# A change to a kernel

A Trainium2 kernel in raw Bass. Each change is traced through the code before it is run; then its result is given, and at the end why.

## The inputs

From the reference program:

~~~python
kernel_name = 'mk_seq_postln_d1_jaxref_r8_5fa99a'
_drawn_inputs = setup_inputs
def setup_inputs(seed: int=0):
    np.random.seed(seed)
    _w = jnp.asarray
    def _L0_attn_setup():
        import jax, jax.numpy as jnp
        import numpy as np
        from jax import lax
        D_MODEL, D_STATE, D_CONV, EXPAND = (128, 16, 4, 2)
        D_INNER = EXPAND * D_MODEL
        B, L = (2, 256)
        key = jax.random.key(seed)
        ks = jax.random.split(key, 8)
        s_in = 1.0 / np.sqrt(D_MODEL)
        s_xp = 1.0 / np.sqrt(D_INNER)
        x = jax.random.normal(ks[0], (B, L, D_MODEL), dtype=jnp.float32)
        W_in = jax.random.uniform(ks[1], (2 * D_INNER, D_MODEL), minval=-s_in, maxval=s_in)
        conv_w = jax.random.uniform(ks[2], (D_INNER, 1, D_CONV), minval=-0.5, maxval=0.5)
        conv_b = jax.random.uniform(ks[3], (D_INNER,), minval=-0.5, maxval=0.5)
        W_xproj = jax.random.uniform(ks[4], (1 + 2 * D_STATE, D_INNER), minval=-s_xp, maxval=s_xp)
        W_dt = jax.random.uniform(ks[5], (D_INNER, 1), minval=-1.0, maxval=1.0)
        b_dt = jax.random.uniform(ks[6], (D_INNER,), minval=-1.0, maxval=1.0)
        A_log = jnp.log(jnp.broadcast_to(jnp.arange(1, D_STATE + 1, dtype=jnp.float32), (D_INNER, D_STATE)))
        D = jnp.ones((D_INNER,), dtype=jnp.float32)
        W_out = jax.random.uniform(ks[7], (D_MODEL, D_INNER), minval=-s_xp, maxval=s_xp)
        return {'x': x, 'W_in': W_in, 'conv_w': conv_w, 'conv_b': conv_b, 'W_xproj': W_xproj, 'W_dt': W_dt, 'b_dt': b_dt, 'A_log': A_log, 'D': D, 'W_out': W_out}
    _L0_attn_in = _L0_attn_setup()
    def _L0_ffn_setup():
        import jax, jax.numpy as jnp
        import numpy as np
        D_MODEL = 128
        HIDDEN = 512
        N_EXPERTS = 8
        TOP_K = 2
        key = jax.random.key(seed)
        k_x, k_r, k_w1, k_w2 = jax.random.split(key, 4)
        x = jax.random.normal(k_x, (2, 128, D_MODEL), dtype=jnp.float32)
        Wr = jax.random.normal(k_r, (D_MODEL, N_EXPERTS), dtype=jnp.float32) * 0.02
        W1 = jax.random.normal(k_w1, (N_EXPERTS, D_MODEL, HIDDEN), dtype=jnp.float32) * 0.02
        W2 = jax.random.normal(k_w2, (N_EXPERTS, HIDDEN, D_MODEL), dtype=jnp.float32) * 0.02
        return {'x': x, 'Wr': Wr, 'W1': W1, 'W2': W2}
    _L0_ffn_in = _L0_ffn_setup()
    _d = {'L0_attn_x': _L0_attn_in['x'], 'L0_attn_W_in': _L0_attn_in['W_in'], 'L0_attn_conv_w': _L0_attn_in['conv_w'], 'L0_attn_conv_b': _L0_attn_in['conv_b'], 'L0_attn_W_xproj': _L0_attn_in['W_xproj'], 'L0_attn_W_dt': _L0_attn_in['W_dt'], 'L0_attn_b_dt': _L0_attn_in['b_dt'], 'L0_attn_A_log': _L0_attn_in['A_log'], 'L0_attn_D': _L0_attn_in['D'], 'L0_attn_W_out': _L0_attn_in['W_out'], 'L0_ffn_Wr': _L0_ffn_in['Wr'], 'L0_ffn_W1': _L0_ffn_in['W1'], 'L0_ffn_W2': _L0_ffn_in['W2']}
    _x0 = _d['L0_attn_x']
    _d['L0_attn_x'] = jax.random.normal(jax.random.fold_in(jax.random.key(seed), 1), (8, 512, 128), dtype=_x0.dtype)
    del _x0
    return _d
def setup_inputs(seed=0):
    import zlib
    import numpy as np
    out = dict(_drawn_inputs(seed))
    spreads = {'L0_attn_D': (1.0, 0.6)}
    factors = {'L0_attn_W_xproj': 8.0, 'L0_attn_W_dt': 8.0, 'L0_attn_b_dt': 8.0, 'L0_attn_A_log': 8.0}
    for name, (base, spread) in spreads.items():
        noise = np.random.default_rng([zlib.crc32(name.encode()), seed]).standard_normal(out[name].shape)
        drawn = base * np.exp(spread * noise) if base else spread * noise
        out[name] = jnp.asarray(drawn.astype(out[name].dtype))
    for name, factor in factors.items():
        out[name] = (out[name] * factor).astype(out[name].dtype)
    return out
~~~

## The kernel

This version passes the check below. Parts that the changes do not touch are left out, as marked.

~~~python
import concourse.bass as bass
from concourse import mybir
from contextlib import ExitStack
F32 = mybir.dt.float32
BF16 = mybir.dt.bfloat16
ALU = mybir.AluOpType
ACT = mybir.ActivationFunctionType
P = 128
B, L, DM = 8, 512, 128
DI, NS, KC = 256, 16, 4
NH = DI // P
TT = L // P
NT = B * TT
EPS = 1e-5
NE, HID = 8, 512
HC = HID // P
RING = 8
NSL = -(-(NT + NE - 1) // RING) * RING
STAGE = 4
XW = DM + 2
NTOK = NT * P
GT = 4
NG = NT // GT
LOG_PQ = [(1.0093576036046876, 1.1060657414085027), (-0.08225355201896584, 3.257478545131043),
          (-1.42473938465796, 2.7021118179052617), (-2.321691391327299, 0.43240818485899907)]
LOG_C = 0.005232626352594947
class Batch:
    def __init__(self, pair, base):
        self.pair, self.base = pair, base
        self.n = 2 * pair + base
        self.turn = pair + base // 2
        self.par = base % 2
        self.first = isinstance(pair, int) and self.n == 0
    def step(self, d):
        return Batch(self.pair, self.base + d)
    def unit(self, s):
        return self.n * NS + s
class Tile:
    def __init__(self, ring, base):
        self.n = RING * ring + base
        self.const = isinstance(self.n, int)
        self.k, self.turn = base % RING, ring + base // RING
        self.s = base % STAGE
        self.sturn = RING // STAGE * ring + base // STAGE
def wait(eng, sem, value):
    if isinstance(value, int) and value <= 0:
        return
    eng.wait_ge(sem, value)
def build(nc, x, xT, winN, winzT, conv_w, conv_b, wxT, w_dt, b_dt, a_log, d_skip, woutT, wr, w1, w2, out):
    ctx = ExitStack()
    with ctx:
        def sb(name, shape, dt=F32):
            return ctx.enter_context(nc.sbuf_tensor(name, shape, dt))
        def pb(name, shape, dt=F32):
            return ctx.enter_context(nc.psum_tensor(name, shape, dt))
        def sem(name):
            return ctx.enter_context(nc.semaphore(name))
# ... lines 58 to 65 left out
        A = sb("A", [P, NH, NS])
# ... lines 67 to 73 left out
        pick = sb("pick", [96, 2 * NS, P], BF16)
# ... lines 75 to 79 left out
        xc = sb("xc", [P, 2, NH, L])
# ... lines 81 to 85 left out
        delta = sb("delta", [P, 2, NH, L])
        u = sb("u", [P, 2, NH, L])
        parts = sb("parts", [96, 2, L], BF16)
# ... lines 89 to 97 left out
        NB4 = 4
        da = sb("da", [P, NB4, NH, L])
        hs = sb("hs", [P, NB4, NH, L])
# ... lines 101 to 115 left out
        XS = TT * XW
# ... lines 117 to 146 left out
        ve2 = sb("ve2", [P, STAGE])
        rs2 = sb("rs2", [P, STAGE])
        num = sb("num", [P, STAGE], mybir.dt.uint32)
        toki = sb("toki", [P, NT], mybir.dt.int32)
        ones_f = sb("ones_f", [P, NE])
        trif = sb("trif", [P, P])
        iot = sb("iot", [P, NT, NE], mybir.dt.int32)
        tnoi = sb("tnoi", [1, NSL, NE], mybir.dt.int32)
        c_d = nc.dram_tensor("C_rows", (2, NS, L), F32, kind="Internal").ap()
        xs_d = nc.dram_tensor("sorted_tokens", (NSL * P, XW), F32, kind="Internal").ap()
        BU = [pb(f"BU{i}", [P, NH, L]) for i in range(2)]
        CB = pb("CB", [P, L])
        Y = pb("Y", [P, NH, L])
        PJ = pb("PJ", [P, L])
        s_w = sem("weights_in")
        s_id = sem("ident_made")
        s_pick = sem("pick_made")
        s_rows = sem("rows_made")
        s_diag = sem("diag_made")
        s_prep = sem("dve_prep")
        s_wcp = sem("wconv_product")
        s_wcc = sem("wconv_copied")
        s_A = sem("A_made")
        s_xT = [sem(f"xT_in{i}") for i in range(2)]
        s_xt = [sem(f"xtok_in{i}") for i in range(2)]
# ... lines 172 to 178 left out
        s_lg = sem("log_steps")
        s_dl = sem("delta_ready")
        s_u = sem("u_ready")
        s_bc = sem("bc_ready")
        s_hi = sem("bc_high")
# ... lines 184 to 188 left out
        s_sz = sem("silu_z_ready")
        s_B = sem("B_spread")
        s_cr = sem("C_rows_ready")
        s_cd = sem("C_rows_in_dram")
        s_C = [sem(f"C_spread{i}") for i in range(NB4)]
        s_a = sem("decay_ready")
        s_ub = sem("ub_ready")
        s_h = sem("h_ready")
        s_hc = sem("hc_ready")
        s_y = sem("y_summed")
# ... lines 199 to 243 left out
        def sequences(eng, body, last):
            body(Batch(0, 0))
            with eng.Fori(0, (B - 2) // 2) as pair:
                body(Batch(pair, 1))
                body(Batch(pair, 2))
            last(Batch(0, B - 1))
        def sorted_tiles(eng, step):
            for i in range(RING):
                step(lambda d, i=i: Tile(0, i + d))
            with eng.Fori(1, NSL // RING - 1) as ring:
                for i in range(RING):
                    step(lambda d, i=i: Tile(ring, i + d))
            for i in range(RING):
                step(lambda d, i=i: Tile(NSL // RING - 1, i + d))
        @block.sync
        def _(sp):
# ... lines 260 to 267 left out
            sp.dma_start(xs_d.rearrange("(j p) c -> p j c", p=P),
                         zero[:, :].unsqueeze(1).to_broadcast([P, NSL, XW])).then_inc(s_zf, 16)
            def load_tokens(b):
                sp.dma_start(xtok[:, b.par, :, :], x[:, bass.ds(b.n * TT, TT), :]).then_inc(s_xt[b.par], 16)
            def c_out(b):
                sp.wait_ge(s_cr, b.n + 1)
                sp.dma_start(c_d[b.par], crow[NS:2 * NS, b.par, :]).then_inc(s_cd, 16)
            def spread_c(b, s):
                if s == 0:
                    sp.wait_ge(s_cd, 16 * (b.n + 1))
                if s % 2 == 1:
                    wait(sp, s_hc, b.unit(s) - NB4 + 2)
                sp.dma_start(csb[:, s % NB4, :],
                             c_d[b.par, s:s + 1, :].to_broadcast([P, L])).then_inc(s_C[s % NB4], 16)
            load_tokens(Batch(0, 0))
            c_out(Batch(0, 0))
            def body(b):
                for s in range(NS):
                    if s == 12 and not b.first:
                        sp.wait_ge(s_oa, b.n)
                    spread_c(b, s)
                    if s == 12:
                        load_tokens(b.step(1))
                    if s == 14:
                        c_out(b.step(1))
            def last_body(b):
                for s in range(NS):
                    spread_c(b, s)
            sequences(sp, body, last_body)
            sp.wait_ge(s_hc, B * NS)
            sp.dma_start(w1_sb.rearrange("p (e h) -> p e h", e=NE), w1).then_inc(s_we, 16)
            sp.wait_ge(s_y, B * NS * NH)
            sp.dma_start(w2_sb.rearrange("p (e k c) -> p e k c", e=NE, k=HC), w2).then_inc(s_we, 16)
            def load_tile(j):
                wait(sp, s_r2, j.n - RING + 1)
                wait(sp, s_num, j.n - RING + 1)
                sp.dma_start(xs_sb[:, j.k, :], xs_d[bass.ds(j.n * P, P), :]).then_inc(s_xs[j.k], 16)
# ... lines 305 to 307 left out
            def step(tile):
                j = tile(RING)
                if not j.const or j.n < NSL:
                    load_tile(j)
            sorted_tiles(sp, step)
        @block.tensor
        def _(pe):
# ... lines 315 to 324 left out
            def conv(b, h, taps=range(KC)):
# ... lines 326 to 334 left out
                for k in taps:
                    last = nc.tensor.matmul(PJ[:, :], wconv[:, h, k, :], xflat[:, bass.ds(b.n * XS + k, L)],
                                            start=(k == 0), stop=(k == KC - 1))
                if KC - 1 in taps:
                    last.then_inc(s_conv, 1)
            def dt(b):
                pe.wait_ge(s_xc, b.n + 1)
                for h in range(NH):
                    last = nc.tensor.matmul(PJ[:, :], wdtb[:, h, :], xc[:, b.par, h, :],
                                            start=(h == 0), stop=(h == NH - 1))
                last.then_inc(s_dt, 1)
            def bc(b):
                pe.wait_ge(s_dtu, 4 * (b.n + 1))
                for h in range(NH):
                    last = nc.tensor.matmul(PJ[0:96, :], wbc[:, h, :, :].rearrange("p a s -> p (a s)"),
                                            xc[:, b.par, h, :], start=(h == 0), stop=(h == NH - 1))
                last.then_inc(s_bc, 1)
            def z(b, h):
                if h == 0:
                    pe.wait_ge(s_rest, b.n + 1)
                    pe.wait_ge(s_cr, b.n + 1)
                    wait(pe, s_oa, b.n - 1)
                else:
                    pe.wait_ge(s_zr, 2 * b.n + 1)
                nc.tensor.matmul(PJ[:, :], winz[:, h * P:(h + 1) * P], xflat[:, bass.ds(b.n * XS + KC - 1, L)],
                                 start=True, stop=True).then_inc(s_z, 1)
            def out_proj(b, after_rest, tiles=range(TT)):
                if 0 in tiles:
                    pe.wait_ge(s_yg, b.n + 1)
                if after_rest:
                    pe.wait_ge(s_rest, b.n + 3)
                    pe.wait_ge(s_cr, b.n + 3)
                for j in tiles:
                    for h in range(NH):
                        last = nc.tensor.matmul(PJ[:, j * P:(j + 1) * P], yg[:, h, j * P:(j + 1) * P],
                                                wout[:, h, :], start=(h == 0), stop=(h == NH - 1))
                if TT - 1 in tiles:
                    last.then_inc(s_o, 1)
            def spread_b(b, s, h):
                m = NH * b.unit(s) + h
                if s == 0 and h == 0:
                    pe.wait_ge(s_lo, b.n + 1)
                wait(pe, s_h, m - 3)
                nc.tensor.matmul(BU[s % 2][:, h, :], pick[:, s, :], parts[:, b.par, :],
                                 start=True, stop=True).then_inc(s_B, 1)
            def y_sum(b, s, h):
                n = b.unit(s)
                if s == 0:
                    wait(pe, s_y2, 0 if b.first else 2 * b.n + h - 1)
                pe.wait_ge(s_hc, n + 1)
                nc.tensor.matmul(Y[:, h, :], ident[:, :], hc[:, s % NB4, h, :],
                                 start=(s == 0), stop=(s == NS - 1)).then_inc(s_y, 1)
            pe.wait_ge(s_pick, 1)
            pe.wait_ge(s_prep, 3)
            first = Batch(0, 0)
            conv(first, 0)
            conv(first, 1)
            dt(first)
            bc(first)
            z(first, 0)
            z(first, 1)
            YLAG = 4
            def half_slot(b, s, h, more):
                spread_b(b, s, h)
                if s >= YLAG:
                    y_sum(b, s - YLAG, h)
                elif not b.first:
                    y_sum(b.step(-1), s - YLAG + NS, h)
            def body(b):
                nb = b.step(1)
                for s in range(NS):
                    for h in range(NH):
                        half_slot(b, s, h, True)
                        if s in (0, 1):
                            conv(nb, 0, [2 * s + h])
                        if s in (3, 4):
                            conv(nb, 1, [2 * (s - 3) + h])
                        if s == 6 and h == 1:
                            dt(nb)
                        if s == 8 and h == 1:
                            bc(nb)
                        if s in (11, 12) and not b.first:
                            out_proj(b.step(-1), s == 11 and h == 0, [2 * (s - 11) + h])
                        if s == 13 and h == 1:
                            z(nb, 0)
                        if s == 15 and h == 1:
                            z(nb, 1)
            def last_body(b):
                for s in range(NS):
                    for h in range(NH):
                        half_slot(b, s, h, False)
                        if s in (6, 7):
                            if s == 6 and h == 0:
                                pe.wait_ge(s_zr, 2 * B)
                            out_proj(b.step(-1), False, [2 * (s - 6) + h])
                for s in range(NS - YLAG, NS):
                    for h in range(NH):
                        y_sum(b, s, h)
                pe.wait_ge(s_h, B * NS * NH)
                pe.wait_ge(s_tri, 6)
                for g in range(NG - 1):
                    turn_tokens(g)
                    if g:
                        logits(g - 1)
                logits(NG - 2)
                pe.wait_ge(s_oa, B - 1)
                out_proj(b, False)
            def turn_tokens(g):
                pe.wait_ge(s_x1, GT * (g + 1))
                wait(pe, s_xTc, g - 1)
                for i in range(GT):
                    last = nc.tensor.transpose(BU[0][:, g % 2, i * P:(i + 1) * P], x1[:, g * GT + i, 0:DM], ident[:, :])
                last.then_inc(s_xTp, 1)
            def logits(g):
                pe.wait_ge(s_xTc, g + 1)
                for i in range(GT):
                    t = g * GT + i
                    last = nc.tensor.matmul(CB[:, t * NE:(t + 1) * NE], x1T[:, g % 2, i * P:(i + 1) * P],
                                            wr_sb[:, :], start=True, stop=True)
                last.then_inc(s_lo8, 1)
# ... lines 455 to 459 left out
            hot_all = hotb[:, :, :].rearrange("p e i -> p (e i)")
            nc.tensor.matmul(Y[:, 0, 0:NE * NT], tri[:, :], hot_all, start=True, stop=True).then_inc(s_rank, 1)
            nc.tensor.matmul(Y[:, 1, 0:NE * NT], ones[:, :], hot_all, start=True, stop=True).then_inc(s_rank, 1)
            def tile_in(j):
                pe.wait_ge(s_xs[j.k], 16 * (j.turn + 1))
                wait(pe, s_txc, j.n)
                nc.tensor.transpose(CB[:, 0:P], xs_sb[:, j.k, 0:DM], ident[:, :]).then_inc(s_tx, 1)
            def expert(j):
                return pe.value_load(exps[0:1, bass.ds(j.n, 1)], min_val=0, max_val=NE - 1)
            def up(j):
                e = expert(j)
                pe.wait_ge(s_txc, j.n + 1)
                wait(pe, s_ge, j.n - 1)
                nc.tensor.matmul(BU[0][:, j.k % 2, :], xsT[:, j.s, :], w1_sb[:, bass.ds(e * HID, HID)],
                                 start=True, stop=True).then_inc(s_m1, 1)
            def turn_hidden(j):
                pe.wait_ge(s_ge, j.n + 1)
                wait(pe, s_thc, j.n - 1)
                for c in range(HC):
                    last = nc.tensor.transpose(BU[1][:, j.k % 2, c * P:(c + 1) * P], hid[:, j.s, c * P:(c + 1) * P],
                                               ident[:, :])
                last.then_inc(s_th, 1)
            def down(j):
                e = expert(j)
                pe.wait_ge(s_thc, j.n + 1)
                wait(pe, s_r2, j.n - 1)
                for c in range(HC):
                    last = nc.tensor.matmul(Y[:, j.k % 2, 0:DM], hidT[:, j.s, c * P:(c + 1) * P],
                                            w2_sb[:, bass.ds(e * (HC * DM) + c * DM, DM)],
                                            start=(c == 0), stop=(c == HC - 1))
                last.then_inc(s_m2, 1)
            def step(tile):
                j = tile(0)
                if not j.const or j.n + 2 < NSL:
                    tile_in(tile(2))
                if not j.const or j.n + 1 < NSL:
                    up(tile(1))
                turn_hidden(j)
                if not j.const or j.n >= 1:
                    down(tile(-1))
# ... lines 500 to 505 left out
            down(Tile(0, NSL - 1))
        @block.scalar
        def _(act):
            act.wait_ge(s_w, 176)
            nc.scalar.activation(A[:, :, :], alog[:, :, :], ACT.Exp).then_inc(s_A, 1)
            act.wait_ge(s_A, 1)
            nc.scalar.mul(A[:, :, :], A[:, :, :], -1.0).then_inc(s_A, 1)
            for h in range(NH):
                act.wait_ge(s_wcp, h + 1)
                nc.scalar.copy(wconv[:, h, :, :].rearrange("p k d -> p (k d)"), PJ[:, :]).then_inc(s_wcc, 1)
            act.wait_ge(s_A, 2)
            act.wait_ge(s_prep, 3)
            def copy_conv(b, h):
                act.wait_ge(s_conv, 2 * b.n + h + 1)
                nc.scalar.activation(cx[:, h, :], PJ[:, :], ACT.Identity, bias=cb[:, h:h + 1]).then_inc(s_cx, 1)
            def silu_x(b):
                act.wait_ge(s_cx, 2 * b.n + 2)
                wait(act, s_y2, 2 * (b.n - 1))
                nc.scalar.activation(xc[:, b.par, :, :], cx[:, :, :], ACT.Silu).then_inc(s_xc, 1)
            def silu_z(b):
                act.wait_ge(s_zr, 2 * b.n + 2)
                wait(act, s_yg, b.n - 1)
                nc.scalar.activation(sz[:, b.par, :, :], zraw[:, :, :], ACT.Silu).then_inc(s_sz, 1)
            def softplus_in(b):
                act.wait_ge(s_dt, b.n + 1)
                wait(act, s_dl, b.n)
                for h in range(NH):
                    nc.scalar.activation(ex[:, h, :], PJ[:, :], ACT.Abs, scale=wdt[:, h:h + 1],
                                         bias=bdt[:, h:h + 1]).then_inc(s_dtu, 1)
                    nc.scalar.activation(relu[:, h, :], PJ[:, :], ACT.Relu, scale=wdt[:, h:h + 1],
                                         bias=bdt[:, h:h + 1]).then_inc(s_dtu, 1)
            def softplus_exp(b):
                act.wait_ge(s_dtu, 4 * (b.n + 1))
                nc.scalar.activation(ex[:, :, :], ex[:, :, :], ACT.Exp, scale=-1.0).then_inc(s_e, 1)
            def square(b, i):
                act.wait_ge(s_e, b.n + 1)
                nc.scalar.activation(sq[:, i, :, :], ex[:, :, :], ACT.Square, bias=logp[:, i:i + 1]).then_inc(s_sq, 1)
            def bc_high(b):
                act.wait_ge(s_bc, b.n + 1)
                wait(act, s_B, (b.n - 1) * NS * NH)
                nc.scalar.copy(parts[:, b.par, :], PJ[0:96, :]).then_inc(s_hi, 1)
            def bc_mid(b):
                act.wait_ge(s_rest, b.n + 1)
                nc.scalar.copy(parts[32:64, b.par, :], rest[32:64, :]).then_inc(s_mid, 1)
                wait(act, s_lo, b.n)
                nc.scalar.copy(mid[64:96, :], rest[64:96, :]).then_inc(s_mid, 1)
            def copy_z(b, h):
                act.wait_ge(s_z, 2 * b.n + h + 1)
                wait(act, s_sz, b.n)
                nc.scalar.copy(zraw[:, h, :], PJ[:, :]).then_inc(s_zr, 1)
            def decay(b, s):
                n = b.unit(s)
                if s == 0:
                    act.wait_ge(s_dl, b.n + 1)
                for h in range(NH):
                    wait(act, s_h, NH * (n - NB4) + h + 1)
                    nc.scalar.activation(da[:, s % NB4, h, :], delta[:, b.par, h, :], ACT.Exp,
                                         scale=A[:, h, s:s + 1]).then_inc(s_a, 1)
            def c_rows(b):
                act.wait_ge(s_bc, b.n + 1)
                for i in range(NB4):
                    wait(act, s_C[i], 16 * (NS // NB4) * (b.n - 1))
                nc.scalar.copy(crow[:, b.par, :], PJ[0:2 * NS, :]).then_inc(s_cr, 1)
            first = Batch(0, 0)
            copy_conv(first, 0)
            copy_conv(first, 1)
            silu_x(first)
            softplus_in(first)
            softplus_exp(first)
# ... lines 575 to 581 left out
            def body(b):
                nb = b.step(1)
                for s in range(NS):
                    decay(b, s)
                    if s == 1 and not b.first:
                        copy_z(b, 1)
                    if s == 4:
                        copy_conv(nb, 0)
                    if s == 7:
                        copy_conv(nb, 1)
                        silu_z(b)
                        silu_x(nb)
                    if s == 9:
                        softplus_in(nb)
                    if s == 10:
                        softplus_exp(nb)
                        square(nb, 0)
                    if s == 11:
                        square(nb, 1)
                        square(nb, 2)
                        bc_high(nb)
                        c_rows(nb)
                    if s == 12:
                        square(nb, 3)
                    if s == 13:
                        bc_mid(nb)
                    if s == 15:
                        copy_z(nb, 0)
            def last_body(b):
                for s in range(NS):
                    decay(b, s)
                    if s == 1:
                        copy_z(b, 1)
                    if s == 4:
                        silu_z(b)
            sequences(act, body, last_body)
            for g in range(NG):
                act.wait_ge(s_xTp, g + 1)
                wait(act, s_lo8, g - 1)
                nc.scalar.copy(x1T[:, g % 2, :], BU[0][:, g % 2, :]).then_inc(s_xTc, 1)
            act.wait_ge(s_dd, 1)
            nc.scalar.activation(wtop[:, :], m2[:, :], ACT.Exp).then_inc(s_ed, 1)
            def copy_tile(j):
                act.wait_ge(s_tx, j.n + 1)
                wait(act, s_m1, j.n - STAGE + 1)
                nc.scalar.copy(xsT[:, j.s, :], CB[:, 0:P]).then_inc(s_txc, 1)
            def gelu(j):
                act.wait_ge(s_m1, j.n + 1)
                wait(act, s_th, j.n - STAGE + 1)
                nc.scalar.activation(hid[:, j.s, :], BU[0][:, j.k % 2, :], ACT.Gelu).then_inc(s_ge, 1)
            def step(tile):
                j = tile(0)
                if not j.const or j.n + 2 < NSL:
                    copy_tile(tile(2))
                if not j.const or j.n + 1 < NSL:
                    gelu(tile(1))
# ... lines 638 to 642 left out
        def _(dve):
            dve.wait_ge(s_w, 176)
            dve.wait_ge(s_id, 2)
            for h in range(NH):
                for k in range(KC):
                    nc.vector.tensor_scalar(diagw[:, h, k, :], ident[:, :], cw[:, h, k:k + 1], None,
                                            ALU.mult).then_inc(s_diag, 1)
            dve.wait_ge(s_iot, 5)
            nc.vector.memset(ones[:, :], 1.0).then_inc(s_tri, 1)
# ... lines 652 to 654 left out
            nc.vector.tensor_copy(tno[:, :, :], tnoi[:, :, :]).then_inc(s_tri, 1)
            nc.vector.memset(ones_f[:, :], 1.0).then_inc(s_tri, 1)
            nc.vector.memset(carry[:, :, :], 1.0).then_inc(s_carry, 1)
            dve.wait_ge(s_carry, 1)
            nc.vector.memset(carry[:, :, 0:1], 0.0).then_inc(s_tri, 1)
            for i, (p, _) in enumerate(LOG_PQ):
                nc.vector.memset(logp[:, i:i + 1], p)
            nc.vector.memset(xTs[:, :, 0:KC - 1], 0.0).then_inc(s_prep, 1)
            for i in range(3):
                last = nc.vector.tensor_copy(wbc[:, :, i, :], wx[:, :, 1:])
            last.then_inc(s_prep, 1)
            nc.vector.tensor_copy(wdtb[:, :, :], wx[:, :, 0:1].to_broadcast([P, NH, P])).then_inc(s_prep, 1)
            dve.wait_ge(s_rows, 5)
            nc.vector.tensor_copy(pick[:, :, :], rows[0:96, :].unsqueeze(2).to_broadcast([96, 2 * NS, P])).then_inc(s_pick, 1)
            def bc_rest(b):
                dve.wait_ge(s_hi, b.n + 1)
                dve.wait_ge(s_cr, b.n + 1)
                wait(dve, s_mid, 2 * b.n)
                nc.vector.tensor_tensor(rest[:, :], PJ[0:96, :], parts[:, b.par, :], ALU.subtract).then_inc(s_rest, 1)
            def bc_low(b):
                dve.wait_ge(s_mid, 2 * b.n + 2)
                nc.vector.tensor_tensor(parts[64:96, b.par, :], rest[64:96, :], mid[64:96, :],
                                        ALU.subtract).then_inc(s_lo, 1)
            def log_step(b, i):
                dve.wait_ge(s_sq, 4 * b.n + i + 1)
                if i:
                    dve.wait_ge(s_lg, 4 * b.n + i)
                before = ex[:, :, :] if i == 0 else sq[:, i - 1, :, :]
                nc.vector.scalar_tensor_tensor(sq[:, i, :, :], sq[:, i, :, :], LOG_PQ[i][1], before,
                                               ALU.add, ALU.mult).then_inc(s_lg, 1)
            def make_delta(b):
                dve.wait_ge(s_lg, 4 * b.n + 4)
                wait(dve, s_a, (b.n - 1) * NS * NH)
                nc.vector.scalar_tensor_tensor(delta[:, b.par, :, :], sq[:, 3, :, :], LOG_C, relu[:, :, :],
                                               ALU.mult, ALU.add).then_inc(s_dl, 1)
            def make_ub(b, s, h):
                if s == 0 and h == 0:
                    dve.wait_ge(s_u, b.n + 1)
                dve.wait_ge(s_B, NH * b.unit(s) + h + 1)
                nc.vector.tensor_tensor(BU[s % 2][:, h, :], BU[s % 2][:, h, :], u[:, b.par, h, :],
                                        ALU.mult).then_inc(s_ub, 1)
            def scan(b, s, h):
                n = b.unit(s)
                dve.wait_ge(s_ub, NH * n + h + 1)
                dve.wait_ge(s_a, NH * n + h + 1)
                if h == 0:
                    wait(dve, s_hc, n - NB4 + 1)
                nc.vector.tensor_tensor_scan(hs[:, s % NB4, h, :], da[:, s % NB4, h, :], BU[s % 2][:, h, :],
                                             0.0, ALU.mult, ALU.add).then_inc(s_h, 1)
            def unit(b, s, more):
                make_ub(b, s, 1)
                scan(b, s, 0)
                if s + 1 < NS:
                    make_ub(b, s + 1, 0)
                elif more:
                    make_ub(b.step(1), 0, 0)
                scan(b, s, 1)
            def add_skip(b):
                wait(dve, s_yg, b.n)
                for h in range(NH):
                    dve.wait_ge(s_y, ((b.n + 1) * NS - 1) * NH + h + 1)
                    nc.vector.scalar_tensor_tensor(y2[:, h, :], xc[:, b.par, h, :], dsk[:, h:h + 1], Y[:, h, :],
                                                   ALU.mult, ALU.add).then_inc(s_y2, 1)
            def add_residual(b):
                dve.wait_ge(s_o, b.n + 1)
                dve.wait_ge(s_xt[b.par], 16 * (b.turn + 1))
                wait(dve, s_x1, TT * b.n)
                nc.vector.tensor_tensor(rs[:, :, :].rearrange("p j c -> p (j c)"), PJ[:, :],
                                        xtok[:, b.par, :, :].rearrange("p j c -> p (j c)"),
                                        ALU.add).then_inc(s_oa, 1)
            def stats(b):
                dve.wait_ge(s_oa, b.n + 1)
                for j in range(TT):
                    nc.vector.bn_stats(st[:, j, :], rs[:, j, :]).then_inc(s_st, 1)
            def mean_var(b):
                wait(dve, s_rstd, b.n)
                dve.wait_ge(s_st, TT * (b.n + 1))
                nc.vector.memset(vare[:, :], EPS).then_inc(s_ve, 1)
                for j in range(TT):
                    nc.vector.bn_aggr(mv[:, j, :], st[:, j, :]).then_inc(s_mv, 1)
                dve.wait_ge(s_mv, TT * (b.n + 1))
                dve.wait_ge(s_ve, 2 * b.n + 1)
                nc.vector.tensor_tensor(vare[:, :], mv[:, :, 1], vare[:, :], ALU.add).then_inc(s_ve, 1)
            def normalize(b):
                dve.wait_ge(s_rstd, b.n + 1)
                for j in range(TT):
                    nc.vector.tensor_scalar(x1[:, bass.ds(b.n * TT + j, 1), 0:DM].rearrange("p a c -> p (a c)"),
                                            rs[:, j, :], mv[:, j, 0:1], rstd[:, j:j + 1],
                                            ALU.subtract, ALU.mult).then_inc(s_x1, 1)
            first = Batch(0, 0)
            for i in range(4):
                log_step(first, i)
            make_delta(first)
            bc_rest(first)
            bc_low(first)
            make_ub(first, 0, 0)
            def body(b):
                nb = b.step(1)
                post = not b.first
                for s in range(NS):
                    unit(b, s, True)
                    if s == 2 and post:
                        add_skip(b.step(-1))
                    if 8 <= s < 12:
                        log_step(nb, s - 8)
                    if s == 9:
                        bc_rest(nb)
                    if s == 11:
                        bc_low(nb)
                    if s == 12:
                        make_delta(nb)
                    if s == 11 and post:
                        add_residual(b.step(-1))
                    if s == 12 and post:
                        stats(b.step(-1))
                    if s == 13 and post:
                        mean_var(b.step(-1))
                    if s == 15 and post:
                        normalize(b.step(-1))
            def last_body(b):
                for s in range(NS):
                    unit(b, s, False)
                    if s == 2:
                        add_skip(b.step(-1))
                    if s == 8:
                        add_residual(b.step(-1))
                    if s == 9:
                        stats(b.step(-1))
                    if s == 10:
                        mean_var(b.step(-1))
                    if s == 12:
                        normalize(b.step(-1))
                add_skip(b)
                add_residual(b)
                stats(b)
                mean_var(b)
                normalize(b)
            sequences(dve, body, last_body)
            steps = [0]
            def link(ins):
                steps[0] += 1
                ins.then_inc(s_rt, 1)
                dve.wait_ge(s_rt, steps[0])
            def per_tile(a):
                return a.unsqueeze(2).to_broadcast([P, NT, NE])
            AX = mybir.AxisListType.X
            nc.vector.tensor_copy(x1[:, :, DM + 1:DM + 2], toki[:, :].unsqueeze(2)).then_inc(s_tok, 1)
            dve.wait_ge(s_lo8, NG)
            dve.wait_ge(s_tri, 6)
# ... lines 804 to 836 left out
            link(nc.vector.tensor_scalar(wtop[:, :], wtop[:, :], 1.0, None, ALU.add))
            nc.vector.reciprocal(x1[:, :, DM:DM + 1], wtop[:, :].unsqueeze(2)).then_inc(s_wt, 1)
            def copy_hidden(j):
                dve.wait_ge(s_th, j.n + 1)
                wait(dve, s_m2, j.n - STAGE + 1)
                nc.vector.tensor_copy(hidT[:, j.s, :], BU[1][:, j.k % 2, :]).then_inc(s_thc, 1)
            def add_expert(j):
                dve.wait_ge(s_m2, j.n + 1)
                wait(dve, s_out[j.s], 16 * j.sturn)
                nc.vector.scalar_tensor_tensor(res[:, j.s, :], Y[:, j.k % 2, 0:DM], xs_sb[:, j.k, DM:DM + 1],
                                               xs_sb[:, j.k, 0:DM], ALU.mult, ALU.add).then_inc(s_r2, 1)
            def stats2(j):
                dve.wait_ge(s_r2, j.n + 1)
                nc.vector.bn_stats(st2[:, j.s, :], res[:, j.s, :]).then_inc(s_st2, 1)
                dve.wait_ge(s_st2, j.n + 1)
                nc.vector.tensor_copy(num[:, j.s:j.s + 1], xs_sb[:, j.k, DM + 1:DM + 2]).then_inc(s_num, 1)
                nc.vector.bn_aggr(mv2[:, j.s, :], st2[:, j.s, :]).then_inc(s_mv2, 1)
            def variance2(j):
                dve.wait_ge(s_mv2, j.n + 1)
                wait(dve, s_pw, j.n - STAGE + 1)
                nc.vector.tensor_scalar(ve2[:, j.s:j.s + 1], mv2[:, j.s, 1:2], EPS, None, ALU.add).then_inc(s_ve2, 1)
            def final_norm(j):
                dve.wait_ge(s_pw, j.n + 1)
                nc.vector.tensor_scalar(res[:, j.s, :], res[:, j.s, :], mv2[:, j.s, 0:1], rs2[:, j.s:j.s + 1],
                                        ALU.subtract, ALU.mult).then_inc(s_fin, 1)
            def step(tile):
                j = tile(0)
                if not j.const or j.n + 1 < NSL:
                    copy_hidden(tile(1))
                add_expert(j)
                if not j.const or j.n >= 2:
                    final_norm(tile(-2))
                stats2(j)
                variance2(j)
# ... lines 871 to 873 left out
            final_norm(Tile(0, NSL - 1))
        @block.gpsimd
        def _(pool):
            nc.gpsimd.memset(ident[:, :], 0.0).then_inc(s_id, 1)
            pool.wait_ge(s_id, 1)
            nc.gpsimd.affine_select(out=ident[:, :], in_=ident[:, :], compare_op=ALU.not_equal, fill=1.0, base=0,
                                    pattern=[[-1, P]], channel_multiplier=1).then_inc(s_id, 1)
            nc.gpsimd.memset(half_neg[:, :], -0.5).then_inc(s_rows, 1)
            nc.gpsimd.memset(rows[:, :], 0.0).then_inc(s_rows, 1)
            for i in range(3):
                pool.wait_ge(s_rows, i + 2)
                nc.gpsimd.affine_select(out=rows[:, :], in_=rows[:, :], compare_op=ALU.not_equal, fill=1.0,
                                        base=-2 * NS * i, pattern=[[-1, 2 * NS]],
                                        channel_multiplier=1).then_inc(s_rows, 1)
            nc.gpsimd.memset(zero[:, :], 0.0).then_inc(s_zc, 1)
            pool.wait_ge(s_zc, 1)
            nc.gpsimd.memset(zero[:, DM + 1:DM + 2], float(NTOK)).then_inc(s_zs, 1)
            nc.gpsimd.iota(iot[:, :, :], pattern=[[0, NT], [-1, NE]], base=NE, channel_multiplier=0).then_inc(s_iot, 1)
            nc.gpsimd.memset(trif[:, :], 1.0).then_inc(s_iot, 1)
            pool.wait_ge(s_iot, 2)
            nc.gpsimd.affine_select(out=trif[:, :], in_=trif[:, :], compare_op=ALU.is_gt, fill=0.0, base=0,
                                    pattern=[[1, P]], channel_multiplier=-1).then_inc(s_iot, 1)
            pool.wait_ge(s_iot, 3)
            nc.gpsimd.iota(tnoi[:, :, :], pattern=[[1, NSL], [0, NE]], base=0, channel_multiplier=0).then_inc(s_iot, 1)
            nc.gpsimd.iota(toki[:, :], pattern=[[P, NT]], base=0, channel_multiplier=1).then_inc(s_iot, 1)
            pool.wait_ge(s_iot, 5)
            def times_c(b, s):
                n = b.unit(s)
                pool.wait_ge(s_h, NH * (n + 1))
                pool.wait_ge(s_C[s % NB4], 16 * (NS // NB4 * b.n + s // NB4 + 1))
                wait(pool, s_y, NH * (n - NB4 + 1))
                nc.gpsimd.tensor_tensor(hc[:, s % NB4, :, :], hs[:, s % NB4, :, :],
                                        csb[:, s % NB4, :].unsqueeze(1).to_broadcast([P, NH, L]),
                                        ALU.mult).then_inc(s_hc, 1)
            def make_u(b):
                pool.wait_ge(s_dl, b.n + 1)
                wait(pool, s_ub, NH * NS * (b.n - 1))
                nc.gpsimd.tensor_tensor(u[:, b.par, :, :], delta[:, b.par, :, :], xc[:, b.par, :, :],
                                        ALU.mult).then_inc(s_u, 1)
            def gate(b):
                pool.wait_ge(s_y2, 2 * (b.n + 1))
                pool.wait_ge(s_sz, b.n + 1)
                wait(pool, s_o, b.n)
                nc.gpsimd.tensor_tensor(yg[:, :, :], y2[:, :, :], sz[:, b.par, :, :], ALU.mult).then_inc(s_yg, 1)
            def norm(b):
                wait(pool, s_x1, TT * b.n)
                pool.wait_ge(s_ve, 2 * b.n + 2)
                nc.gpsimd.tensor_tensor(rstd[:, :], vare[:, :], half_neg[:, :], ALU.pow).then_inc(s_rstd, 1)
            make_u(Batch(0, 0))
            def body(b):
                post = not b.first
                for s in range(NS):
                    times_c(b, s)
                    if s == 3 and post:
                        gate(b.step(-1))
                    if s == 12:
                        make_u(b.step(1))
                    if s == 13 and post:
                        norm(b.step(-1))
            def last_body(b):
                for s in range(NS):
                    times_c(b, s)
                    if s == 3:
                        gate(b.step(-1))
                    if s == 11:
                        norm(b.step(-1))
                gate(b)
                norm(b)
            sequences(pool, body, last_body)
            pool.wait_ge(s_slot, 1)
            pool.wait_ge(s_wt, 1)
            pool.wait_ge(s_tok, 1)
            pool.wait_ge(s_zf, 16)
            pool.wait_ge(s_x1, NT)
            for t in range(NT):
                nc.gpsimd.indirect_dma_start(xs_d, bass.IndirectOffsetOnAxis(ap=slot[:, t:t + 1], axis=0),
                                             x1[:, t, :], None).then_inc(s_sc, 16)
            def scatter(n):
                pool.wait_ge(s_fin, n + 1)
                pool.wait_ge(s_num, n + 1)
                nc.gpsimd.indirect_dma_start(out, bass.IndirectOffsetOnAxis(ap=num[:, n % STAGE:n % STAGE + 1], axis=0),
                                             res[:, n % STAGE, :], None, bounds_check=NTOK - 1,
                                             oob_is_err=False).then_inc(s_out[n % STAGE], 16)
            for n in range(NSL):
                if n >= 2:
                    scatter(n - 2)
                pool.wait_ge(s_ve2, n + 1)
                wait(pool, s_fin, n - STAGE + 1)
                nc.gpsimd.tensor_tensor(rs2[:, n % STAGE:n % STAGE + 1], ve2[:, n % STAGE:n % STAGE + 1],
                                        half_neg[:, 0:1], ALU.pow).then_inc(s_pw, 1)
            scatter(NSL - 2)
            scatter(NSL - 1)
            for k in range(STAGE):
                pool.wait_ge(s_out[k], 16 * NSL // STAGE)
def kernel(**inputs):
    import numpy as np
# ... lines 970 to 992 left out
    args = [nc.dram_tensor(f"in_{k}", v.shape, mybir.dt.from_np(v.dtype), kind="ExternalInput").ap()
            for k, v in arrays.items()]
    out = nc.dram_tensor("out_dram", (NTOK, DM), F32, kind="ExternalOutput").ap()
# ... lines 996 to 999 left out
~~~

## The check

Each version is built for the chip and then run in the instruction-level simulator with its race detector on. The run must end, and the outputs must be finite and agree with the reference within bounds. A version can fail by a data race, a semaphore race, a deadlock, NaN or inf, wrong values, a read of memory that it has not written, or a refusal by the build. The simulator fills memory that was never written with NaN and refuses most reads of bytes that still belong to an earlier tile.

## Change 1, to the kernel above

~~~diff
--- before.py
+++ after.py
@@ -16,6 +16,8 @@
 HC = HID // P
 RING = 8
 NSL = -(-(NT + NE - 1) // RING) * RING
+YLAG = 4
+BLEAD = 2
 STAGE = 4
 XW = DM + 2
 NTOK = NT * P
@@ -156,6 +158,7 @@
         xs_d = nc.dram_tensor("sorted_tokens", (NSL * P, XW), F32, kind="Internal").ap()
         BU = [pb(f"BU{i}", [P, NH, L]) for i in range(2)]
         CB = pb("CB", [P, L])
+        b_bank = lambda s: BU[s % NB4 // 2][:, s % 2, :]
         Y = pb("Y", [P, NH, L])
         PJ = pb("PJ", [P, L])
         s_w = sem("weights_in")
@@ -370,12 +373,11 @@
                                                 wout[:, h, :], start=(h == 0), stop=(h == NH - 1))
                 if TT - 1 in tiles:
                     last.then_inc(s_o, 1)
-            def spread_b(b, s, h):
-                m = NH * b.unit(s) + h
-                if s == 0 and h == 0:
+            def spread_b(b, s):
+                if s == 0:
                     pe.wait_ge(s_lo, b.n + 1)
-                wait(pe, s_h, m - 3)
-                nc.tensor.matmul(BU[s % 2][:, h, :], pick[:, s, :], parts[:, b.par, :],
+                wait(pe, s_ub, b.unit(s) - NB4 + 1)
+                nc.tensor.matmul(b_bank(s), pick[:, s, :], parts[:, b.par, :],
                                  start=True, stop=True).then_inc(s_B, 1)
             def y_sum(b, s, h):
                 n = b.unit(s)
@@ -393,9 +395,13 @@
             bc(first)
             z(first, 0)
             z(first, 1)
-            YLAG = 4
+            for s in range(BLEAD):
+                spread_b(first, s)
             def half_slot(b, s, h, more):
-                spread_b(b, s, h)
+                if h == 0 and s + BLEAD < NS:
+                    spread_b(b, s + BLEAD)
+                elif h == 0 and more:
+                    spread_b(b.step(1), s + BLEAD - NS)
                 if s >= YLAG:
                     y_sum(b, s - YLAG, h)
                 elif not b.first:
@@ -430,7 +436,7 @@
                 for s in range(NS - YLAG, NS):
                     for h in range(NH):
                         y_sum(b, s, h)
-                pe.wait_ge(s_h, B * NS * NH)
+                pe.wait_ge(s_ub, B * NS)
                 pe.wait_ge(s_tri, 6)
                 for g in range(NG - 1):
                     turn_tokens(g)
@@ -515,6 +521,7 @@
                 nc.scalar.copy(wconv[:, h, :, :].rearrange("p k d -> p (k d)"), PJ[:, :]).then_inc(s_wcc, 1)
             act.wait_ge(s_A, 2)
             act.wait_ge(s_prep, 3)
+            act.wait_ge(s_prep, 4)
             def copy_conv(b, h):
                 act.wait_ge(s_conv, 2 * b.n + h + 1)
                 nc.scalar.activation(cx[:, h, :], PJ[:, :], ACT.Identity, bias=cb[:, h:h + 1]).then_inc(s_cx, 1)
@@ -542,7 +549,7 @@
                 nc.scalar.activation(sq[:, i, :, :], ex[:, :, :], ACT.Square, bias=logp[:, i:i + 1]).then_inc(s_sq, 1)
             def bc_high(b):
                 act.wait_ge(s_bc, b.n + 1)
-                wait(act, s_B, (b.n - 1) * NS * NH)
+                wait(act, s_B, (b.n - 1) * NS)
                 nc.scalar.copy(parts[:, b.par, :], PJ[0:96, :]).then_inc(s_hi, 1)
             def bc_mid(b):
                 act.wait_ge(s_rest, b.n + 1)
@@ -557,9 +564,9 @@
                 n = b.unit(s)
                 if s == 0:
                     act.wait_ge(s_dl, b.n + 1)
+                wait(act, s_h, n - NB4 + 1)
                 for h in range(NH):
-                    wait(act, s_h, NH * (n - NB4) + h + 1)
-                    nc.scalar.activation(da[:, s % NB4, h, :], delta[:, b.par, h, :], ACT.Exp,
+                    nc.scalar.activation(da[:, s % NB4, h, 1:], delta[:, b.par, h, 1:], ACT.Exp,
                                          scale=A[:, h, s:s + 1]).then_inc(s_a, 1)
             def c_rows(b):
                 act.wait_ge(s_bc, b.n + 1)
@@ -664,6 +671,7 @@
                 last = nc.vector.tensor_copy(wbc[:, :, i, :], wx[:, :, 1:])
             last.then_inc(s_prep, 1)
             nc.vector.tensor_copy(wdtb[:, :, :], wx[:, :, 0:1].to_broadcast([P, NH, P])).then_inc(s_prep, 1)
+            nc.vector.memset(da[:, :, :, 0:1], 0.0).then_inc(s_prep, 1)
             dve.wait_ge(s_rows, 5)
             nc.vector.tensor_copy(pick[:, :, :], rows[0:96, :].unsqueeze(2).to_broadcast([96, 2 * NS, P])).then_inc(s_pick, 1)
             def bc_rest(b):
@@ -687,28 +695,27 @@
                 wait(dve, s_a, (b.n - 1) * NS * NH)
                 nc.vector.scalar_tensor_tensor(delta[:, b.par, :, :], sq[:, 3, :, :], LOG_C, relu[:, :, :],
                                                ALU.mult, ALU.add).then_inc(s_dl, 1)
-            def make_ub(b, s, h):
-                if s == 0 and h == 0:
+            def make_ub(b, s):
+                n = b.unit(s)
+                if s == 0:
                     dve.wait_ge(s_u, b.n + 1)
-                dve.wait_ge(s_B, NH * b.unit(s) + h + 1)
-                nc.vector.tensor_tensor(BU[s % 2][:, h, :], BU[s % 2][:, h, :], u[:, b.par, h, :],
-                                        ALU.mult).then_inc(s_ub, 1)
-            def scan(b, s, h):
+                dve.wait_ge(s_B, n + 1)
+                wait(dve, s_hc, n - NB4 + 1)
+                nc.vector.tensor_tensor(hs[:, s % NB4, :, :], b_bank(s).unsqueeze(1).to_broadcast([P, NH, L]),
+                                        u[:, b.par, :, :], ALU.mult).then_inc(s_ub, 1)
+            def scan(b, s):
                 n = b.unit(s)
-                dve.wait_ge(s_ub, NH * n + h + 1)
-                dve.wait_ge(s_a, NH * n + h + 1)
-                if h == 0:
-                    wait(dve, s_hc, n - NB4 + 1)
-                nc.vector.tensor_tensor_scan(hs[:, s % NB4, h, :], da[:, s % NB4, h, :], BU[s % 2][:, h, :],
+                dve.wait_ge(s_ub, n + 1)
+                dve.wait_ge(s_a, NH * (n + 1))
+                flat = hs[:, s % NB4, :, :].rearrange("p h t -> p (h t)")
+                nc.vector.tensor_tensor_scan(flat, da[:, s % NB4, :, :].rearrange("p h t -> p (h t)"), flat,
                                              0.0, ALU.mult, ALU.add).then_inc(s_h, 1)
             def unit(b, s, more):
-                make_ub(b, s, 1)
-                scan(b, s, 0)
                 if s + 1 < NS:
-                    make_ub(b, s + 1, 0)
+                    make_ub(b, s + 1)
                 elif more:
-                    make_ub(b.step(1), 0, 0)
-                scan(b, s, 1)
+                    make_ub(b.step(1), 0)
+                scan(b, s)
             def add_skip(b):
                 wait(dve, s_yg, b.n)
                 for h in range(NH):
@@ -747,7 +754,7 @@
             make_delta(first)
             bc_rest(first)
             bc_low(first)
-            make_ub(first, 0, 0)
+            make_ub(first, 0)
             def body(b):
                 nb = b.step(1)
                 post = not b.first
@@ -899,7 +906,7 @@
             pool.wait_ge(s_iot, 5)
             def times_c(b, s):
                 n = b.unit(s)
-                pool.wait_ge(s_h, NH * (n + 1))
+                pool.wait_ge(s_h, n + 1)
                 pool.wait_ge(s_C[s % NB4], 16 * (NS // NB4 * b.n + s // NB4 + 1))
                 wait(pool, s_y, NH * (n - NB4 + 1))
                 nc.gpsimd.tensor_tensor(hc[:, s % NB4, :, :], hs[:, s % NB4, :, :],
~~~

### Trace

1. Hunks in diff order:
   - `YLAG`, `BLEAD` become module constants.
   - `b_bank(s)` names one of four [P, L] regions of `BU`.
   - `spread_b` drops `h`, writes `b_bank(s)`, waits on `s_ub`, and increments `s_B` once per unit.
   - Two spreads are issued before the loop, and `half_slot` runs two units ahead.
   - The PE tail wait becomes `s_ub >= B * NS`.
   - ACT adds a wait on `s_prep` 4.
   - `bc_high` uses `(b.n - 1) * NS`.
   - `decay` waits on `s_h` once per unit and writes columns `1:` of `da`.
   - DVE adds a memset of column 0 of `da`.
   - `make_ub` writes `hs` for both halves; `scan` runs over 1024 elements in place; `unit` is reordered.
   - The DVE prologue makes one `make_ub` call.
   - `times_c` waits for `n + 1` on `s_h`.

2. Banks. `BU[i]` is [128, 2, 512] in F32, which is 4096 bytes per partition, or two 2 KiB banks. `BU[s % NB4 // 2][:, s % 2, :]` gives for s = 0, 1, 2, 3 the regions BU0/0, BU0/1, BU1/0, BU1/1, and s = 4 returns to BU0/0. NS = 16 is a multiple of 4, so the cycle carries over batches. Is a bank rewritten too early? `wait(pe, s_ub, b.unit(s) - NB4 + 1)` at unit 4 asks for 1, which is unit 0's multiply complete. At unit 20 it asks for 17, unit 16. Only `make_ub` now reads the bank, so its reuse is ordered.

3. Operand legality of `make_ub`. It takes one PSUM input (broadcast over h) and `u` from SBUF. The Trainium skill's PSUM page allows a VectorE instruction at most one tensor input from PSUM; this has one. The output is SBUF, F32, [P, 2, 512]. The shapes agree.

4. Reuse of `hs`. `make_ub` at unit n writes slot n % 4 after `wait(dve, s_hc, n - NB4 + 1)`; n = 4 asks for 1, so `times_c` of unit 0 has read the slot. The scan of unit n waits `s_ub >= n + 1`, which orders the same-engine read after the write. Input and output of the scan are the same addresses element for element, and the recurrence state is carried, so no shifted overlap exists.

5. Does the fused scan leak half 0 into half 1? Element 512 multiplies the state by `da[:, slot, 1, 0]`. The memset writes 0.0 over `da[:, :, :, 0:1]`, all slots and halves, and `decay` writes only `1:`. The state is multiplied by zero there, provided it is finite. The first element of half 0 begins from 0.0. ACT waits `s_prep` 4 before `decay`, and DVE's scan waits `s_a >= NH * (n + 1)`, so the memset is ordered before both. The arithmetic holds.

6. `decay` at unit n waits `s_h >= n - 3`; unit 4 asks for 1, the scan of unit 0. `s_a` still rises by two per unit, so `make_delta`'s `(b.n - 1) * NS * NH` keeps its meaning. `s_B` now rises by one; its printed consumers are `make_ub` (`n + 1`) and `bc_high` (`(b.n - 1) * NS`), both rescaled. `s_h` consumers are `decay` and `times_c`, also rescaled.

7. Consumers of `s_ub`: `spread_b`, `scan`, the PE tail and one more in the Pool block, `make_u`:
   `wait(pool, s_ub, NH * NS * (b.n - 1))`.
   The diff has no hunk there. Its sole printed incrementer, `make_ub`, formerly fired 32 times per batch and now fires 16. Is the stale value merely stricter, or out of reach?

8. Values by hand. Pool's `body(b)` calls `make_u(b.step(1))` after `times_c(b, 12)`.
   - Body 0: `make_u` for batch 1 needs 0, so no wait is emitted in the straight code.
   - Body 1: batch 2 needs 32 * 1 = 32. Pool has finished `times_c` through unit 28, so `s_hc` is 29. DVE reaches `make_ub` of unit 31, which needs `s_hc >= 28`. Satisfied: `s_ub` reaches 32 and Pool goes on. DVE's next, unit 32, waits `s_u >= 3`, which this `make_u` then supplies. This trip is late but completes.
   - Body 2: batch 3 needs 32 * 2 = 64. Pool stands after unit 44, with `s_hc` 45 and `s_u` 3.

9. How far can DVE carry `s_ub` meanwhile? `make_ub` of unit 47 needs `s_hc >= 44`, which is met, giving `s_ub` = 48. Next, `unit(b, 15, True)` calls `make_ub(b.step(1), 0)` for batch 3, whose first line is `dve.wait_ge(s_u, b.n + 1)`, that is 4. The only instruction that makes `s_u` 4 is the `make_u` held on Pool at 64. DVE cannot pass 48, and Pool cannot pass below 64. Pool's queue is FIFO, so no later Pool instruction runs past that wait. The two engines wait on each other for ever.

10. Could another engine release it? PE runs ahead by `BLEAD` spreads into the PSUM banks, but it increments `s_B`, not `s_ub`. No printed line outside `make_ub` touches `s_ub` as an increment. Left-out lines include ACT's prologue and DVE's tail; none is needed for this count.

11. Would something fail before batch 2? The early `spread_b(first, 0)` waits `s_lo` 1, which follows `bc_low`, and PE's z products stand before it in the queue, so that chain is unchanged. At s = 14 the next batch's spread waits `s_lo` for nb, produced by DVE after unit 11 from ACT's `bc_mid` at s = 13; ACT's decay there needs only the scan of unit 9, so no cycle forms. `add_skip` after unit 2 needs PE's trip s = 3, whose spread of unit 5 needs `s_ub >= 16b + 2`, already at 16b + 4.

12. PSUM tail: `s_ub >= 128` covers every multiply that reads `BU`; the scans no longer touch PSUM. That replacement is adequate, though the stall arrives long before it.

13. Weighing: the rebuilt buffers, the zero column and the bank rotation stand up on the printed waits. The single certain fault is the unscaled `s_ub` threshold in `make_u`, harmless for batches 1 and 2 and unreachable for batch 3 on every schedule. The forecast is a hang with Pool at 64 and DVE waiting for `s_u` 4.

Verdict before the run: it deadlocks (chance of passing: 3 in 100).

### Result

The version deadlocked.

~~~text
DeadlockException: Deadlock detected!
simulate(): machine quiescent with 12 timeline(s) still parked — deadlock:
  Core 0: DVE waits for PL, PL waits for DVE.
  The program has branches, so an instruction said to be still to come may never run.
  Core 0: DVE is stuck at I-6076 (FusedRegOps, just before kernel.py:704): u_ready (Sem122) is 3 and must be >= 4. PL I-5123 (TensorTensor, kernel.py:918) adds 1 on each pass of its loop, and PL is stuck in that loop at I-5301; 1 more instruction would add to it.
  Core 0: PL is stuck at I-5301 (TensorTensor, kernel.py:918): ub_ready (Sem139) is 48 and must be >= 64. DVE I-3698 (TensorTensor, kernel.py:704) adds 1 on each pass of its loop, and DVE is stuck in that loop at I-6076; 46 more instructions would add to it.
  Core 0: PE is stuck at I-583 (Matmult, kernel.py:387): hc_ready (Sem141) is 45 and must be >= 46. PL I-4998 (TensorTensor, kernel.py:912) adds 1 on each pass of its loop, and PL is stuck in that loop at I-5301; 47 more instructions would add to it.
  Core 0: SP is stuck at I-117 (DMACopy, kernel.py:283): hc_ready (Sem141) is 45 and must be >= 47. PL I-4998 (Tenso
~~~

## Trying a fix

Steps 7 to 9 found it. PL's `ub_ready` line, 48 against 64, is `make_u` of batch 3; DVE's `u_ready` line, 3 against 4, is its partner. PE and SP wait on `hc_ready`, held by Pool. `make_u` needs the per-unit count; the message is cut after SP.

~~~diff
--- before.py
+++ after.py
@@ -915,5 +915,5 @@
             def make_u(b):
                 pool.wait_ge(s_dl, b.n + 1)
-                wait(pool, s_ub, NH * NS * (b.n - 1))
+                wait(pool, s_ub, NS * (b.n - 1))
                 nc.gpsimd.tensor_tensor(u[:, b.par, :, :], delta[:, b.par, :, :], xc[:, b.par, :, :],
                                         ALU.mult).then_inc(s_u, 1)
~~~

For batch 3 the wait becomes 32, exactly the multiplies of batches 0 and 1, so every reader of the `u` half being rewritten has finished, and DVE has already reached 48. The other printed waits on `s_ub`, `s_B` and `s_h` carry the new counts. The remaining risk is a fault in the later batches or the tail that the stall hid, perhaps through a left-out line; the printed waits show none. Chance of passing: 90 in 100.

The patched version passed the check.

The patched version passes, so the threshold was the fault that stopped the run, and no later fault shows in the check; it was not run on a chip. The one-line patch cures it: 16 counts per batch are what `make_ub` gives. It adds no order and gives up nothing of the change, since Pool, having finished `times_c` of unit s = 12, has already waited for later units' scans. The printed code shows no other place to mend.

## Why change 1 failed

The deciding rule is that a threshold must be reachable by the increments that can come before the waiter's own next step. It comes from the code, and the runs confirm it. Before the change `make_ub` incremented `s_ub` twice per unit, 32 times per batch, so the same line in `make_u` was exact. A chip would hang too: the cycle lies in the program's own waits.

The trace in hindsight. The trace's forecast was right. Steps 7 to 9 decided it.

Two statements outside the cause are false. Step 2 says "Only `make_ub` now reads the bank". ACT's `x1T` copy and `gelu` and DVE's `copy_hidden` also read `BU` after the batch loop; the sentence holds only inside that loop. Step 9 calls `dve.wait_ge(s_u, b.n + 1)` the first line of `make_ub`; the first line is `n = b.unit(s)`, and the wait on `s_u` is its first wait, so the count does not change.

Beyond the hang itself, the failing run settled only that the loop reaches batch 2 without an earlier stop. The patched version keeps the tail wait of step 12 and passes, so the check found no fault in that wait. Step 10 set the left-out lines aside; both runs agree with its count.

To carry over. When a change alters how many times an instruction increments a semaphore, list every wait on that semaphore on all engines, including those in functions the diff does not touch, and compare each threshold with the most the producer can reach before it needs the waiter.
